# A change to a kernel

A Trainium2 kernel in raw Bass. Each change is traced through the code before it is run; then its result is given, and at the end why.

## The kernel

This version passes the check below. Parts that the changes do not touch are left out, as marked.

~~~python
from contextlib import ExitStack, contextmanager
import concourse.bass as bass
from concourse import mybir
F32 = mybir.dt.float32
F32R = mybir.dt.float32r
I32 = mybir.dt.int32
ALU = mybir.AluOpType
ACT = mybir.ActivationFunctionType
AX = mybir.AxisListType
P = 128
D = 256
DC = D // P
TOK = 128
PAIR = 2 * TOK
# ... lines 15 to 19 left out
    def sem(name):
        made.append(nc.alloc_semaphore(name=f"{tag}_{name}"))
        return made[-1]
# ... lines 23 to 27 left out
        self.eng, self.sem, self.n = eng, sem, 0
# ... lines 29 to 45 left out
def split_passes(hi_lo_a, hi_lo_b):
    (ah, al), (bh, bl) = hi_lo_a, hi_lo_b
    return ((ah, bh), (ah, bl), (al, bh))
# ... lines 49 to 58 left out
def cross_attention(nc, ident, gate, x_src, x_dst, ctxT, wqT, wkT, wvT, woT, bias, ln2, H, tag):
    B, _, S = ctxT.shape
    HD = wqT.shape[1]
    dh = HD // H
    C = HD // P
    HC = H // C
    G = H // 4
    SCALE = float(dh) ** -0.5
    NP = x_src.shape[0] // PAIR
# ... lines 68 to 77 stand in the diff
        wq_raw = sb("wq_raw", [P, DC, HD])
        wq = [sb("wq_hi", [P, DC, HD], F32R), sb("wq_lo", [P, DC, HD], F32R)]
        wo_raw = sb("wo_raw", [P, C, D])
        wo = [sb("wo_hi", [P, C, D], F32R), sb("wo_lo", [P, C, D], F32R)]
        wk = sb("wk", [P, DC, HD])
        wv = sb("wv", [P, DC, HD])
        cx = sb("cx", [P, DC, S])
# ... lines 85 to 87 left out
        kbias = sb("kbias", [P, C])
        vbias = sb("vbias", [S, HD])
        obias = sb("obias", [P, D])
        ln_sb = sb("ln_sb", [P, 2, DC])
        kt = sb("kt", [P, C, S])
        kt_part = [sb("kt_hi", [P, C, S], F32R), sb("kt_lo", [P, C, S], F32R)]
        kblk = [sb("kblk_hi", [P, C, HC, S], F32R), sb("kblk_lo", [P, C, HC, S], F32R)]
# ... lines 95 to 100 stand in the diff
        xn = sb("xn", [P, 2, 2, D])
        xt = sb("xt", [P, DC, PAIR])
        xt_part = [sb("xt_hi", [P, DC, PAIR], F32R), sb("xt_lo", [P, DC, PAIR], F32R)]
        qt = sb("qt", [P, C, PAIR])
        q_part = [sb("q_hi", [P, 2, C, PAIR], F32R), sb("q_lo", [P, 2, C, PAIR], F32R)]
        prob = sb("prob", [P, 2, H, S])
        negmax = sb("negmax", [P, H])
        rsum = sb("rsum", [P, 2, 2, H])
        rwide = sb("rwide", [P, 2, HD])
        pt = [sb("pt_hi", [P, 2, H, PAIR], F32R), sb("pt_lo", [P, 2, H, PAIR], F32R)]
# ... lines 111 to 116 left out
        ps_o = ctx.enter_context(nc.psum_tensor(f"{tag}_ps_o", [P, C, PAIR], F32))
        ps_m = ctx.enter_context(nc.psum_tensor(f"{tag}_ps_m", [P, 512 * max(1, C // 2)], F32))
        def diag(v):
            step = P + dh
            return [v[0:S, c * HC * P:c * HC * P + HC * step].rearrange("s (j w) -> s j w", w=step)[:, :, 0:dh]
                    for c in range(C)]
        s_w = [sem(f"w{i}") for i in range(6)]
# ... lines 124 to 133 stand in the diff
        qt_raw, q_hi, q_lo = sem("qt_raw"), sem("s_q_hi"), sem("s_q_lo")
        kt_raw, kt_hi, kt_lo, kb_hi, kb_lo = (sem(n) for n in ("s_kt", "s_kt_hi", "s_kt_lo", "s_kb_hi", "s_kb_lo"))
        vt_raw, v_hi, v_lo = sem("s_vt"), sem("s_v_hi"), sem("s_v_lo")
        d_sub, a_exp, d_r = sem("sub"), sem("exp"), sem("r")
        t_hi, t_lo = sem("t_hi"), sem("t_lo")
        r_wide, rt_copied = sem("r_wide"), sem("rt_copied")
        o_raw, o_hi, o_lo, d_fin = sem("o_raw"), sem("s_o_hi"), sem("s_o_lo"), sem("fin")
        own_v, own_a, own_p = sem("own_v"), sem("own_a"), sem("own_p")
        def batches(eng, body, own=None):
# ... lines 143 to 151 left out
        def _(sp):
            def load_x(n, at):
                sp.dma_start(x[:, at % RING, :, :], xs[n]).then_inc(x_in[at % RING], 16)
            def load_ctx(b):
                sp.dma_start(cx[:, :, :], ctxT[b].rearrange("(c p) s -> p c s", p=P)).then_inc(s_ctx, 16)
# ... lines 157 to 161 left out
            if bias:
                bq, bk, bv, bo = bias
                small += [(qbias[:, :], bq),
                          (kbias[:, :], bk),
                          (vbias[:, :], spread(bv.rearrange("(a n) -> a n", a=1), 0, S)),
                          (obias[:, :], spread(bo.rearrange("(a n) -> a n", a=1), 0, P))]
            if ln2:
# ... lines 169 to 204 stand in the diff
                pe.wait_ge(s_ctx, 16 * b + 16)
                for c in range(C):
                    for k in range(DC):
                        mm = pe.matmul(ps_m[:, c * S:(c + 1) * S], wk[:, k, c * P:(c + 1) * P], cx[:, k, :],
                                       start=k == 0, stop=k == DC - 1)
                mm.then_inc(e_k, 1)
            def v_proj():
                for k in range(DC):
                    mm = pe.matmul(ps_m[0:S, 0:HD], cx[:, k, :], wv[:, k, :], start=k == 0, stop=k == DC - 1)
                mm.then_inc(e_v, 1)
            def x_transpose(n, par):
                pe.wait_ge(ln_done, n + 1)
                for c in range(DC):
                    for t in range(2):
                        at = c * PAIR + t * TOK
                        mm = pe.transpose(ps_m[:, at:at + TOK], xn[:, par, t, c * P:(c + 1) * P], ident[:, :])
                mm.then_inc(e_xt, 1)
            def q_proj(n):
# ... lines 223 to 232 left out
            def scores(n, t, T):
                par = (t // 2) % 2
                cols = slice((t % 2) * TOK, (t % 2) * TOK + TOK)
                for g in range(G):
                    per = min(HC, 4)
                    for j in range(4 // per):
                        h = 4 * g + j * per
                        c = h // HC
                        for i, (a, kk) in enumerate(split_passes(q_part, kblk)):
                            mm = pe.matmul(ps_s[:, g, j * per * S:(j + 1) * per * S], a[:, par, c, cols],
# ... lines 243 to 251 stand in the diff
                    for j in range(4):
# ... lines 253 to 269 stand in the diff
                    for t in range(2):
                        at = c * PAIR + t * TOK
                        mm = pe.transpose(ps_m[:, at:at + TOK], rwide[:, t, c * P:(c + 1) * P], ident[:, :])
                mm.then_inc(e_rt, 1)
            def out_proj(n):
# ... lines 275 to 283 left out
                mm.then_inc(e_o, 1)
            pe.wait_ge(s_w[0], 16)
            k_proj(0, 0)
            pe.wait_ge(kt_raw, 1)
            pe.wait_ge(s_w[1], 16)
            v_proj()
            pe.wait_ge(vt_raw, 1)
            x_transpose(0, 0)
            pe.wait_ge(xt_raw, 1)
            pe.wait_ge(w_hi, 2)
            pe.wait_ge(w_lo, 2)
            q_proj(0)
# ... lines 296 to 353 stand in the diff
        def _(act):
            own = Own(act, own_a)
            def x_parts(n):
                act.wait_ge(e_xt, n + 1)
                if not (isinstance(n, int) and n == 0):
# ... lines 359 to 366 left out
                ins.then_inc(xt_raw, 1)
                act.wait_ge(xt_raw, n + 1)
# ... lines 369 to 371 left out
            def q_parts(n, par):
# ... lines 373 to 381 left out
                ins.then_inc(qt_raw, 1)
                act.wait_ge(qt_raw, n + 1)
                act.activation(q_part[0][:, par, :, :], qt[:, :, :], ACT.Copy).then_inc(q_hi, 1)
            def k_parts(b):
# ... lines 386 to 395 left out
                ins.then_inc(kt_raw, 1)
                act.wait_ge(kt_raw, b + 1)
                act.activation(kt_part[0][:, :, :], kt[:, :, :], ACT.Copy).then_inc(kt_hi, 1)
            def v_parts(b, n):
                act.wait_ge(vt_raw, b + 1)
                if n is not None:
                    act.wait_ge(e_pv, n)
# ... lines 403 to 410 stand in the diff
                                   ACT.Copy).then_inc(t_hi, 1)
            def exp(T, t):
                act.wait_ge(d_sub, T + 1)
# ... lines 414 to 423 stand in the diff
            if bias:
                own.step(act.activation(qbias[:, :], qbias[:, :], ACT.Copy, scale=SCALE))
            k_parts(0)
            act.wait_ge(s_zeros, 2)
            v_parts(0, None)
            for i, (hi, raw) in enumerate(((wq, wq_raw), (wo, wo_raw))):
                act.wait_ge(s_w[2 + i], 16)
                act.activation(hi[0][:, :, :], raw[:, :, :], ACT.Copy).then_inc(w_hi, 1)
            x_parts(0)
            q_parts(0, 0)
            def body(b, first):
# ... lines 435 to 467 stand in the diff
            own = Own(pool, own_p)
            own.link(pool.memset(one[:, :], 1.0))
            own.step(pool.memset(head_mask[:, :], 1.0))
            own.step(pool.affine_select(out=head_mask[:, :], in_=head_mask[:, :], compare_op=ALU.is_ge, fill=0.0,
# ... lines 472 to 498 stand in the diff
                                   ALU.subtract).then_inc(xt_lo, 1)
            def q_low(n, par):
                pool.wait_ge(q_hi, n + 1)
                pool.tensor_tensor(q_part[1][:, par, :, :], qt[:, :, :], q_part[0][:, par, :, :],
# ... lines 503 to 508 stand in the diff
                pool.wait_ge(d_r, 2 * n + t + 1)
                if not (isinstance(n, int) and n == 0):
                    pool.wait_ge(e_rt, n)
# ... lines 512 to 521 stand in the diff
                for c in range(C):
                    ins = pool.tensor_tensor(kblk[1][:, c, :, :], spread(kt_part[1][:, c, :].unsqueeze(1), 1, HC),
                                             spread(head_mask[:, :].unsqueeze(2), 2, S), ALU.mult)
                ins.then_inc(kb_lo, 1)
            def v_low(b):
                pool.wait_ge(v_hi, b + 1)
                for c, (hi, lo) in enumerate(zip(diag(vpad[0]), diag(vpad[1]))):
                    ins = pool.tensor_tensor(lo, vt[:, c * P:(c + 1) * P].rearrange("s (j w) -> s j w", w=dh),
# ... lines 530 to 567 stand in the diff
            own = Own(dve, own_v)
            def ln_stats(src, par, done):
                for t in range(2):
                    own.link(dve.bn_stats(stats[:, t, :], src[:, t, :]))
                own.wait()
                for t in range(2):
                    own.link(dve.bn_aggr(mv[:, par, t, :], stats[:, t, :]))
                own.wait()
                rsqrt_guess(own, dve, mv[:, par, :, 1], rs[:, par, 0, :], rs[:, par, 1, :], rs[:, par, 2, :])
                dve.tensor_scalar(rs[:, par, 2, :].bitcast(I32), rs[:, par, 2, :].bitcast(I32), -1, RSQRT_MAGIC,
                                  ALU.mult, ALU.add).then_inc(done, 1)
            def stats_1(n, par, at, times):
                dve.wait_ge(x_in[at], 16 * times)
                if not (isinstance(n, int) and n < 2):
                    dve.wait_ge(ln_done, n - 1)
                ln_stats(x[:, at, :, :], par, stat1)
            def stats_2(n, par):
# ... lines 585 to 590 stand in the diff
                    dve.wait_ge(v_lo, b)
                if bias:
                    dve.tensor_tensor(vt[:, :], ps_m[0:S, 0:HD], vbias[:, :], ALU.add).then_inc(vt_raw, 1)
                else:
                    dve.tensor_copy(vt[:, :], ps_m[0:S, 0:HD]).then_inc(vt_raw, 1)
# ... lines 596 to 603 left out
            sc = ps_s[:, :, 0:4 * S].rearrange("p g (h s) -> p g h s", h=4)
            def shift(T, t):
                dve.wait_ge(e_s, T + 1)
                own.step(dve.tensor_reduce(negmax[:, :].rearrange("p (g h) -> p g h", h=4), sc, AX.X, ALU.max,
                                           negate=True))
                if not (isinstance(T, int) and T < 2):
                    dve.wait_ge(e_t, G * (T - 1))
# ... lines 611 to 618 stand in the diff
                                      ps_t[0:S, g % 2, :].rearrange("s (h q) -> s h q", h=4),
                                      pt[0][0:S, par, 4 * g:4 * g + 4, cols], ALU.subtract).then_inc(t_lo, 1)
            def recip_sum(T, par, t):
# ... lines 622 to 624 left out
            def normalize(n):
                dve.wait_ge(e_pv, n + 1)
                dve.wait_ge(rt_copied, n + 1)
# ... lines 628 to 640 stand in the diff
            own.wait()
            dve.sem_inc(s_zeros, 1)
            stats_1(0, 0, 0, 1)
            for part in pt:
# ... lines 645 to 691 stand in the diff
        self.K = {"w1": w1T.shape[0] // P, "w2": w2T.shape[0] // P, "h1": h1T.shape[0] // P,
                  "h2": h2T.shape[0] // P, "w3": w3T.shape[0] // P}
        self.src = []
        self.at = {}
        col = 0
        for name, w in (("w1", w1T), ("w2", w2T), ("h1", h1T), ("h2", h2T), ("w3", w3T)):
            self.at[name] = (col, w.shape[1])
# ... lines 699 to 704 left out
    def chunk(self, w, name, k, a, b):
        at, width = self.at[name]
        return w[:, at + k * width + a:at + k * width + b]
def feed_forward(nc, ident, gate, x_src, x_dst, fw, w, scales, s3, exact, tag):
    BT = 4
    BLK = BT * TOK
    NB = x_src.shape[0] // BLK
    HC = fw.K["h1"]
    XR = 2
    xs = x_src.rearrange("(n t p) d -> n p t d", t=BT, p=P)
    xd = x_dst.rearrange("(n t p) d -> n p t d", t=BT, p=P)
    ADT = F32R if exact else F32
    PARTS = 2 if exact else 1
    U = 2 * HC
    with semaphores(nc, tag) as sem, ExitStack() as ctx:
        def sb(name, shape, dt=F32):
            return ctx.enter_context(nc.sbuf_tensor(f"{tag}_{name}", shape, dt))
        x = sb("x", [P, XR, BT, D])
        stats = sb("stats", [P, BT, 6])
        mv = sb("mv", [P, BT, 2])
        rs = sb("rs", [P, 4, BT])
        xn = sb("xn", [P, BT, D])
# ... lines 727 to 729 left out
        raw = sb("raw", [P, 2, BLK]) if exact else None
# ... lines 731 to 736 left out
        x_in = [sem(f"x_in{i}") for i in range(XR)]
        x_out = [sem(f"x_out{i}") for i in range(XR)]
        stat, ln, e_xt, xt_raw, xt_hi, xt_lo = (sem(n) for n in ("stat", "ln", "pe_xt", "xt_raw", "s_xt_hi", "s_xt_lo"))
# ... lines 740 to 745 left out
        def blocks(eng, body, own=None, end=NB // XR):
# ... lines 747 to 756 left out
        def _(sp):
            def load(b, at):
                sp.dma_start(x[:, at, :, :], xs[b]).then_inc(x_in[at], 16)
            def body(b, u, i, first, ahead=None):
                if not first:
                    sp.wait_ge(x_out[1 - u], 16 * (i + u))
                load(b + 1 if ahead is None else ahead, 1 - u)
                sp.wait_ge(d_y, 2 * b + 2)
                sp.dma_start(xd[b], x[:, u, :, :]).then_inc(x_out[u], 16)
# ... lines 766 to 770 left out
            for u in range(XR):
                sp.wait_ge(x_out[u], 16 * (NB // XR))
        @block.tensor
        def _(pe):
            def x_transpose(b):
# ... lines 776 to 779 left out
                mm.then_inc(e_xt, 1)
# ... lines 781 to 792 left out
            def body(b, u_, i_, first):
                for j in range(HC):
                    if j == 0:
                        pe.wait_ge(xt_hi if exact else xt_raw, b + 1)
# ... lines 797 to 803 left out
                for u in range(U):
# ... lines 805 to 808 left out
                    if u < HC:
                        ready = (lambda k: ((a_hi if exact else a_raw, HC * b + k + 1), (a_lo, HC * b + k + 1)))
                        product(ps[:, u % 4, :], "h1", u, ha, ready if u == 0 else None).then_inc(e_u, 1)
                    else:
                        ready = (lambda k: ((u_hi if exact else u_raw, U * b + k + 1), (u_lo, U * b + k + 1)))
                        product(ps[:, u % 4, :], "h2", u - HC, hb, ready if u == HC else None).then_inc(e_u, 1)
                pe.wait_ge(xt_raw, b + 1)
# ... lines 816 to 831 left out
        def _(act):
            own = Own(act, own_a)
            def x_out_of_psum(b):
                act.wait_ge(e_xt, b + 1)
                if exact:
                    if not (isinstance(b, int) and b == 0):
                        act.wait_ge(xt_lo, b)
                    act.activation(xt[:, :, :], ps_x[:, :, :], ACT.Copy).then_inc(xt_raw, 1)
                    act.wait_ge(xt_raw, b + 1)
                    act.activation(xt_part[0][:, :, :], xt[:, :, :], ACT.Copy).then_inc(xt_hi, 1)
                else:
                    act.activation(xt_part[0][:, :, :], ps_x[:, :, :], ACT.Copy).then_inc(xt_raw, 1)
            def a_high(b, j):
                if exact:
                    act.wait_ge(a_raw, HC * b + j + 1)
                    act.activation(ha[0][:, j, :], raw[:, j % 2, :], ACT.Copy).then_inc(a_hi, 1)
            x_out_of_psum(0)
            def body(b, u_, i_, first):
# ... lines 850 to 858 left out
                for u in range(U):
# ... lines 860 to 869 left out
                    act.activation(raw[:, u % 2, :], ps[:, u % 4, :], ACT.Gelu, scale=scale).then_inc(u_raw, 1)
                    act.wait_ge(u_raw, U * b + u + 1)
                    act.activation(dst, raw[:, u % 2, :], ACT.Copy).then_inc(u_hi, 1)
# ... lines 873 to 875 left out
        def _(pool):
            own = Own(pool, own_p)
            def layer_norm(b, at):
                pool.wait_ge(stat, b + 1)
                if not (isinstance(b, int) and b == 0):
                    pool.wait_ge(e_xt, b)
# ... lines 882 to 893 left out
            def body(b, u, i, first):
                layer_norm(b + 1, 1 - u)
                x_low(b + 1)
# ... lines 897 to 950 left out
def self_attention(nc, ident, gate, x_src, x_dst, wq_src, wk_src, wv_src, ws_src, wo_src, bo_src, B, H, topk):
    N = x_src.shape[0] // B
    NT = N // TOK
    KC = N // P
    HD = wq_src.shape[1]
# ... lines 956 to 980 left out
        assert slot not in AT
# ... lines 982 to 990 left out
    with semaphores(nc, "E") as sem, ExitStack() as ctx:
        def sb(name, shape, dt=F32):
            return ctx.enter_context(nc.sbuf_tensor(f"E_{name}", shape, dt))
        xp = sb("xp", [P, 2, 2, D])
        stats = sb("stats", [P, 2, 6])
        mv = sb("mv", [P, 2, 2, 2])
        rs = sb("rs", [P, 2, 4, 2])
        xn = sb("xn", [P, 2, 2, D])
# ... lines 999 to 1012 left out
        pt = [sb("pt_hi", [P, 2, KC, PAIR], F32R), sb("pt_lo", [P, 2, KC, PAIR], F32R)]
# ... lines 1014 to 1024 left out
        before, equal = (wwide[:, :, :, :].rearrange("p n t w -> p (n t w)")[:, i * NT * H * H:(i + 1) * NT * H * H]
                         .rearrange("p (t i j) -> p t i j", i=H, j=H) for i in range(2))
# ... lines 1027 to 1033 left out
        ps_o = ctx.enter_context(nc.psum_tensor("E_ps_o", [P, 2, PAIR], F32))
# ... lines 1035 to 1039 left out
        stat, ln = sem("stat"), sem("ln")
        c_hi, c_lo = sem("convert_hi"), sem("convert_lo")
        e_s, e_t, e_pv, e_m = sem("pe_s"), sem("pe_t"), sem("pe_pv"), sem("pe_item")
        m_act, m_dve = sem("item_act"), sem("item_dve")
        d_max, a_exp, t_hi, t_lo = sem("max"), sem("exp"), sem("t_hi"), sem("t_lo")
# ... lines 1045 to 1051 left out
        def batches(eng, body, own=None, waits=True):
# ... lines 1053 to 1107 left out
        def _(pe):
# ... lines 1109 to 1156 left out
            def x_transpose(q, done):
                pe.wait_ge(ln, done)
                for k in range(DC):
                    for t in range(2):
                        at = k * PAIR + t * TOK
# ... lines 1162 to 1170 left out
            def k_proj(n):
                for i, (k, (w, a)) in enumerate((k, x) for k in range(DC) for x in split_passes(wk, xt_part)):
                    mm = pe.matmul(ps_m[:, :], w[:, k, :], a[:, k, n * 512:(n + 1) * 512], start=i == 0,
                                   stop=i == 3 * DC - 1)
                return mm
            def q_proj(j, n):
                for i, (k, (w, a)) in enumerate((k, x) for k in range(DC) for x in split_passes(wq, xt_part)):
                    mm = pe.matmul(ps_m[:, :], w[:, k, j, :], a[:, k, n * 512:(n + 1) * 512], start=i == 0,
                                   stop=i == 3 * DC - 1)
                return mm
            def v_proj(n):
                for t in range(4):
                    cols = slice((4 * n + t) * TOK, (4 * n + t + 1) * TOK)
                    for i, (k, (a, w)) in enumerate((k, x) for k in range(DC) for x in split_passes(xt_part, wv)):
                        mm = pe.matmul(ps_m[:, t * P:(t + 1) * P], a[:, k, cols], w[:, k, :], start=i == 0,
                                       stop=i == 3 * DC - 1)
                return mm
# ... lines 1188 to 1194 left out
            def p_transpose(v, b):
                for g in range(2):
                    if v:
                        pe.wait_ge(t_lo, 2 * SLOTS * b + 2 * (v - 1) + g + 1)
                    for i in range(4):
                        at = (4 * g + i) * P
                        mm = pe.transpose(ps_t[:, g, i, :], prob[:, v % 2, at:at + P], ident[:, :])
                    mm.then_inc(e_t, 1)
# ... lines 1203 to 1310 left out
            def exp(v, b):
                act.wait_ge(d_max, SLOTS * b + v + 1)
                if v >= 2:
                    act.wait_ge(e_t, 2 * SLOTS * b + 2 * (v - 1))
                act.activation(prob[:, v % 2, :], ps_s[:, v % 2, :], ACT.Exp, bias=negmax[:, v % 4:v % 4 + 1],
                               scale=1.0, accum_out=den[:, head(v), v % NT:v % NT + 1]).then_inc(a_exp, 1)
            def prob_hi(v, b):
                u = v // 2
                if u >= 2 and v % 2 == 0:
                    act.wait_ge(e_pv, UNITS * b + u - 1)
                for g in range(2):
                    act.wait_ge(e_t, 2 * SLOTS * b + 2 * v + g + 1)
                    act.activation(pt[0][:, u % 2, 4 * g:4 * g + 4, (v % 2) * TOK:(v % 2 + 1) * TOK],
                                   ps_t[:, g, :, :], ACT.Copy).then_inc(t_hi, 1)
# ... lines 1325 to 1333 left out
            def out_hi(c, n, b):
                act.wait_ge(m_dve, DVE_M * b + count(READS_DVE, r_item(c, n) + 1))
                act.activation(o_part[0][:, c, n * 512:(n + 1) * 512], ot[:, n, :], ACT.Copy).then_inc(o_hi, 1)
# ... lines 1337 to 1388 left out
            def layer_norm(q, n, wait_xn):
                pool.wait_ge(stat, n + 1)
                wait_xn()
                newton(own, pool, rs[:, q % 2, 1, :], rs[:, q % 2, 2, :], rs[:, q % 2, 3, :])
                for t in range(2):
                    ins = pool.tensor_scalar(xn[:, q % 2, t, :], xp[:, q % 2, t, :], mv[:, q % 2, t, 0:1],
                                             rs[:, q % 2, 2, t:t + 1], ALU.subtract, ALU.mult)
                ins.then_inc(ln, 1)
# ... lines 1397 to 1401 left out
            def widen(c, n, b):
                pool.wait_ge(d_wgt, CP * b + c + 1)
                if c:
                    pool.wait_ge(e_m, M * b + r_item(c - 1, n) + 1)
                pool.tensor_tensor(wwide[:, n, :, :].rearrange("p t (j w) -> p t j w", j=2),
                                   spread(wgt[:, :, 4 * n:4 * n + 4].rearrange("p j t -> p t j").unsqueeze(3), 3, dh),
                                   one[:, :].unsqueeze(2).unsqueeze(3).broadcast_to([P, 4, 2, dh]),
                                   ALU.mult).then_inc(p_wide, 1)
# ... lines 1410 to 1481 left out
            def prob_lo(v, b):
                u = v // 2
                for g in range(2):
                    dve.wait_ge(t_hi, 2 * SLOTS * b + 2 * v + g + 1)
                    at = (slice(None), u % 2, slice(4 * g, 4 * g + 4), slice((v % 2) * TOK, (v % 2 + 1) * TOK))
                    dve.tensor_tensor(pt[1][at], ps_t[:, g, :, :], pt[0][at], ALU.subtract).then_inc(t_lo, 1)
# ... lines 1488 to 1555 left out
    RING = 4
# ... lines 1557 to 1605 left out
    with semaphores(nc, "G") as sem, nc.Block() as block:
# ... lines 1607 to 1630 left out
    with semaphores(nc, "S") as sem, nc.Block() as block:
# ... lines 1632 to 1649 left out
def gated_layers(nc, t, only=None):
    T = t["x"].shape[0]
# ... lines 1652 to 1674 left out
        for layer, src, dst in zip(layers, (t["x"], x1, x2, x3), (x1, x2, x3, t["out"])):
# ... lines 1676 to 1692 left out
        elif name in ("L0_xattn_bq", "L0_xattn_bk", "L1_xattn_ln_scale", "L1_xattn_ln_bias", "L0_ffn_w1_s",
                      "L0_ffn_w2_s", "L0_ffn_h1_s", "L0_ffn_h2_s"):
# ... lines 1695 to 1709 left out
~~~

## The check

Each version is built for the chip and then run in the instruction-level simulator with its race detector on. The run must end, and the outputs must be finite and agree with the reference within bounds. A version can fail by a data race, a semaphore race, a deadlock, NaN or inf, wrong values, a read of memory that it has not written, or a refusal by the build. The simulator fills memory that was never written with NaN and refuses most reads of bytes that still belong to an earlier tile. The race detector takes semaphore waits and drains, with what follows from them, as order. Queue order serves between TensorE's matmuls and transposes, except in the row-tile case below; on another engine it does not order a compute instruction's write after an earlier compute instruction's read, whatever the distance. It also counts as data races, when nothing orders them, two engines on one PSUM bank and 32-partition quadrant, reads included; two matmuls from different row tiles of one tiling mode into one bank and quadrant; and two Pool instructions in which different Q7 cores both read or both write the same 16 partitions, the cores being counted from each operand's start partition. A wait on an engine's compute instruction covers its earlier compute instructions. Most reads of SBUF or PSUM bytes last written under another tensor's name are refused, padding included.

## Change 1, to the kernel above

~~~diff
--- before.py
+++ after.py
@@ -68,10 +68,11 @@
     PB = NP // B
     TB = 2 * PB
     RING = 4
+    AHEAD = 3 if ln2 else 2
     QW = C * PAIR
     xs = x_src.rearrange("(n t p) d -> n p t d", t=2, p=P)
     xd = x_dst.rearrange("(n t p) d -> n p t d", t=2, p=P)
-    assert PB == RING and 4 * S <= 512
+    assert PB == RING and 4 * S <= 512 and H % 8 == 0
     with semaphores(nc, tag) as sem, ExitStack() as ctx:
         def sb(name, shape, dt=F32):
             return ctx.enter_context(nc.sbuf_tensor(f"{tag}_{name}", shape, dt))
@@ -95,6 +96,7 @@
         vt = sb("vt", [S, HD])
         vpad = [sb("vpad_hi", [P, H * P + P], F32R), sb("vpad_lo", [P, H * P + P], F32R)]
         x = sb("x", [P, RING, 2, D])
+        res = sb("res", [P, RING, 2, D])
         stats = sb("stats", [P, 2, 6])
         mv = sb("mv", [P, 2, 2, 2])
         rs = sb("rs", [P, 2, 4, 2])
@@ -124,10 +126,12 @@
         s_small = sem("small")
         s_ctx = sem("ctx")
         x_in = [sem(f"x_in{i}") for i in range(RING)]
+        r_in = [sem(f"r_in{i}") for i in range(RING)]
         x_out = [sem(f"x_out{i}") for i in range(RING)]
         s_const, s_zeros = sem("head_mask_made"), sem("vpad_zeroed")
         w_hi, w_lo, s_qb = sem("w_hi"), sem("w_lo"), sem("qb")
-        stat1, stat2, ln1, ln_done = sem("stat1"), sem("stat2"), sem("ln1"), sem("ln_done")
+        stat1, stat2, rs1, rs2, ln1, ln2_done = (sem(n) for n in ("stat1", "stat2", "rs1", "rs2", "ln1", "ln2_done"))
+        ln_done = ln2_done if ln2 else ln1
         e_xt, e_q, e_s, e_t, e_pv, e_rt, e_o, e_k, e_v = (sem(n) for n in (
             "pe_xt", "pe_q", "pe_s", "pe_t", "pe_pv", "pe_rt", "pe_o", "pe_k", "pe_v"))
         xt_raw, xt_hi, xt_lo = sem("xt_raw"), sem("s_xt_hi"), sem("s_xt_lo")
@@ -169,36 +173,35 @@
                 small += [(ln_sb[:, i, :], v) for i, v in enumerate(ln2)]
             for dst, src in small:
                 sp.dma_start(dst, src).then_inc(s_small, 16)
-            for n in range(1, RING - 1):
+            for n in range(1, AHEAD + 1):
                 load_x(n, n)
-            def body(b, first):
+            def store(n, p):
+                sp.wait_ge(d_fin, n + 1)
+                sp.dma_start(xd[n], res[:, p % RING, :, :]).then_inc(x_out[p % RING], 16)
+            def body(b, first, last=False):
                 for p in range(PB):
                     n = PB * b + p
-                    if p == 0:
+                    if p == 1:
                         sp.wait_ge(e_v, b + 1)
-                        if first or B > 1:
-                            load_ctx_next(b, first)
-                    if not (first and p == 0):
-                        sp.wait_ge(d_fin, n)
-                        sp.dma_start(xd[n - 1], x[:, (p - 1) % RING, :, :]).then_inc(x_out[(p - 1) % RING], 16)
-                        sp.wait_ge(x_out[(p - 1) % RING], 16 * (b + (1 if p else 0)))
-                    load_next(n, p)
-            def load_ctx_next(b, first):
-                sp.dma_start(cx[:, :, :], ctxT[b + 1].rearrange("(c p) s -> p c s", p=P)).then_inc(s_ctx, 16)
-            def load_next(n, p):
-                load_x(n + RING - 1, p - 1)
+                        load_ctx(0 if last else b + 1)
+                    if not first:
+                        sp.wait_ge(x_out[p], 16 * b)
+                    sp.dma_start(res[:, p, :, :], xs[n]).then_inc(r_in[p], 16)
+                    m = p + AHEAD + 1
+                    if not (first and m < RING):
+                        sp.wait_ge(ln1, n + AHEAD - 2)
+                    load_x(m - PB if last and m >= PB else n + AHEAD + 1, m)
+                    if not (first and p < 2):
+                        store(n - 2, p - 2)
             body(0, True)
             with sp.Fori(1, B - 1) as b:
                 body(b, False)
-            def load_ctx_next(b, first):
-                load_ctx(0)
-            def load_next(n, p):
-                load_x(n + RING - 1 if p == 0 else p - 1, p - 1)
-            body(B - 1, False)
-            sp.wait_ge(d_fin, NP)
-            sp.dma_start(xd[NP - 1], x[:, RING - 1, :, :]).then_inc(x_out[RING - 1], 16)
+            body(B - 1, False, True)
+            for n in (NP - 2, NP - 1):
+                store(n, n)
             for i in range(RING):
                 sp.wait_ge(x_out[i], 16 * B)
+                sp.wait_ge(x_in[i], 16 * len(range(i, NP + AHEAD + 1, RING)))
         @block.tensor
         def _(pe):
             def k_proj(b, t):
@@ -243,9 +246,9 @@
                                            kk[:, c, h % HC:h % HC + per, :],
                                            start=i == 0, stop=i == 2)
                 mm.then_inc(e_s, 1)
-            def p_transpose(T, t):
+            def p_transpose(T, t, half):
                 pe.wait_ge(a_exp, T + 1)
-                for g in range(G):
+                for g in range(G // 2 * half, G // 2 * (half + 1)):
                     u = G * T + g
                     if not (isinstance(u, int) and u < 2):
                         pe.wait_ge(t_lo, u - 1)
@@ -253,17 +256,18 @@
                         mm = pe.transpose(ps_t[0:S, g % 2, j * TOK:(j + 1) * TOK],
                                           prob[:, t % 2, 4 * g + j, :], ident[:, :])
                     mm.then_inc(e_t, 1)
-            def pv(n, par):
-                pe.wait_ge(t_lo, G * (2 * n + 2))
-                for c in range(C):
-                    i = 0
-                    for j in range(HC):
-                        h = c * HC + j
-                        for v, a in split_passes(vpad, pt):
-                            mm = pe.matmul(ps_o[:, c, :], v[:, h * P:(h + 1) * P], a[:, par, h, :],
-                                           start=i == 0, stop=i == 3 * HC - 1)
-                            i += 1
-                mm.then_inc(e_pv, 1)
+            def pv(n, par, part):
+                if part == 0:
+                    pe.wait_ge(t_lo, G * (2 * n + 1) + G // 2)
+                elif part == 2:
+                    pe.wait_ge(t_lo, G * (2 * n + 2))
+                for h in range(H // 4 * part, H // 4 * (part + 1)):
+                    c, j = divmod(h, HC)
+                    for i, (v, a) in enumerate(split_passes(vpad, pt)):
+                        mm = pe.matmul(ps_o[:, c, :], v[:, h * P:(h + 1) * P], a[:, par, h, :],
+                                       start=j == 0 and i == 0, stop=j == HC - 1 and i == 2)
+                if part == 3:
+                    mm.then_inc(e_pv, 1)
             def r_transpose(n):
                 pe.wait_ge(r_wide, 2 * n + 2)
                 for c in range(C):
@@ -296,58 +300,75 @@
             def body(b, first):
                 for p in range(PB):
                     n = PB * b + p
-                    lag = not (first and p == 0)
                     T = 2 * n
+                    one_before, two_before = not first or p >= 1, not first or p >= 2
+                    if one_before:
+                        p_transpose(T - 1, 1, 0)
                     if p == 0:
                         pe.wait_ge(kb_hi, b + 1)
                         pe.wait_ge(kb_lo, b + 1)
                     pe.wait_ge(q_hi, n + 1)
                     pe.wait_ge(q_lo, n + 1)
-                    if lag:
+                    if one_before:
                         pe.wait_ge(d_sub, T)
                     scores(n, 2 * p, T)
-                    if not lag:
-                        pe.wait_ge(qt_raw, 1)
-                    elif not (first and p == 1):
-                        pe.wait_ge(d_fin, n - 1)
+                    if p == 1 and not first:
+                        pe.wait_ge(vt_raw, b + 1)
+                    elif two_before:
+                        pe.wait_ge(rt_copied, n - 1)
+                    else:
+                        pe.wait_ge(qt_raw, n + 1)
                     x_transpose(n + 1, (p + 1) % 2)
-                    if lag:
-                        p_transpose(T - 1, 1)
-                        if not (first and p == 1):
+                    if one_before:
+                        if two_before:
                             pe.wait_ge(o_raw, n - 1)
                         if p == 1:
                             pe.wait_ge(v_hi, b + 1)
                             pe.wait_ge(v_lo, b + 1)
-                        pv(n - 1, (p - 1) % 2)
+                        pv(n - 1, (p - 1) % 2, 0)
+                        p_transpose(T - 1, 1, 1)
+                    if p == PB - 1:
                         pe.wait_ge(xt_raw, n + 2)
-                        r_transpose(n - 1)
-                        if p == 0:
-                            pe.wait_ge(rt_copied, n)
-                            v_proj()
+                        k_proj(b + 1, n)
+                    if one_before:
+                        pv(n - 1, (p - 1) % 2, 1)
+                    if two_before:
+                        if p == PB - 1:
+                            pe.wait_ge(kt_raw, b + 2)
+                        else:
+                            pe.wait_ge(xt_raw, n + 2)
+                        out_proj(n - 2)
+                    p_transpose(T, 0, 0)
                     pe.wait_ge(d_sub, T + 1)
                     scores(n, 2 * p + 1, T + 1)
-                    if not lag:
+                    if two_before:
+                        pe.wait_ge(d_fin, n - 1)
+                    else:
                         pe.wait_ge(xt_raw, n + 2)
-                    elif p == 0:
-                        pe.wait_ge(vt_raw, b + 1)
-                    else:
+                    q_proj(n + 1)
+                    if one_before:
+                        pv(n - 1, (p - 1) % 2, 2)
+                    p_transpose(T, 0, 1)
+                    if one_before:
+                        pe.wait_ge(qt_raw, n + 2)
+                        r_transpose(n - 1)
+                        pv(n - 1, (p - 1) % 2, 3)
+                    if p == 0 and not first:
                         pe.wait_ge(rt_copied, n)
-                    if p == PB - 1:
-                        k_proj(b + 1, n)
-                        pe.wait_ge(kt_raw, b + 2)
-                    q_proj(n + 1)
-                    p_transpose(T, 0)
-                    if lag:
-                        pe.wait_ge(qt_raw, n + 2)
-                        out_proj(n - 1)
+                        v_proj()
             batches(pe, body)
             n = NP
-            pe.wait_ge(qt_raw, n + 1)
-            p_transpose(2 * n - 1, 1)
+            p_transpose(2 * n - 1, 1, 0)
             pe.wait_ge(o_raw, n - 1)
-            pv(n - 1, (n - 1) % 2)
+            pv(n - 1, (n - 1) % 2, 0)
+            p_transpose(2 * n - 1, 1, 1)
+            pv(n - 1, (n - 1) % 2, 1)
+            pe.wait_ge(rt_copied, n - 1)
+            out_proj(n - 2)
+            pv(n - 1, (n - 1) % 2, 2)
             pe.wait_ge(d_fin, n - 1)
             r_transpose(n - 1)
+            pv(n - 1, (n - 1) % 2, 3)
             pe.wait_ge(rt_copied, n)
             out_proj(n - 1)
         @block.scalar
@@ -403,8 +424,8 @@
                 for c, dst in enumerate(diag(vpad[0])):
                     ins = act.activation(dst, vt[:, c * P:(c + 1) * P].rearrange("s (j w) -> s j w", w=dh), ACT.Copy)
                 ins.then_inc(v_hi, 1)
-            def prob_hi(T, par, t):
-                for g in range(G):
+            def prob_hi(T, par, t, half):
+                for g in range(G // 2 * half, G // 2 * (half + 1)):
                     act.wait_ge(e_t, G * T + g + 1)
                     dst = pt[0][0:S, par, 4 * g:4 * g + 4, t * TOK:(t + 1) * TOK]
                     act.activation(dst, ps_t[0:S, g % 2, :].rearrange("s (h q) -> s h q", h=4),
@@ -414,10 +435,14 @@
                 act.activation(prob[:, t, :, :], prob[:, t, :, :], ACT.Exp).then_inc(a_exp, 1)
             def rt_copy(n):
                 act.wait_ge(e_rt, n + 1)
+                if not (isinstance(n, int) and n == 0):
+                    act.wait_ge(o_raw, n)
                 act.activation(rt[:, :, :], ps_m[:, 0:QW].rearrange("p (c q) -> p c q", c=C),
                                ACT.Copy).then_inc(rt_copied, 1)
             def out_hi(n):
                 act.wait_ge(o_raw, n + 1)
+                if not (isinstance(n, int) and n == 0):
+                    act.wait_ge(e_o, n)
                 act.activation(o_part[0][:, :, :], ot[:, :, :], ACT.Copy).then_inc(o_hi, 1)
             if small_n := 16 * ((4 if bias else 0) + (2 if ln2 else 0)):
                 act.wait_ge(s_small, small_n)
@@ -435,33 +460,36 @@
                 for p in range(PB):
                     n = PB * b + p
                     T = 2 * n
-                    lag = not (first and p == 0)
+                    one_before, two_before = not first or p >= 1, not first or p >= 2
+                    if one_before:
+                        if not first or p >= 3:
+                            act.wait_ge(e_pv, n - 2)
+                        prob_hi(T - 1, (p - 1) % 2, 1, 0)
+                    if two_before:
+                        out_hi(n - 2)
                     x_parts(n + 1)
-                    if lag:
-                        if not (first and p == 1):
-                            act.wait_ge(e_pv, n - 1)
-                        prob_hi(T - 1, (p - 1) % 2, 1)
-                    exp(T, 0)
-                    if lag:
-                        rt_copy(n - 1)
-                        if p == 0:
-                            v_parts(b, n)
-                        if not (first and p == 1):
-                            act.wait_ge(e_o, n - 1)
-                        out_hi(n - 1)
+                    if one_before:
+                        prob_hi(T - 1, (p - 1) % 2, 1, 1)
                     if p == PB - 1:
                         k_parts(b + 1)
+                    exp(T, 0)
+                    if two_before:
+                        act.wait_ge(e_pv, n - 1)
+                    prob_hi(T, p % 2, 0, 0)
                     q_parts(n + 1, (p + 1) % 2)
-                    if not (first and p <= 1):
-                        act.wait_ge(e_pv, n - 1)
-                    prob_hi(T, p % 2, 0)
+                    prob_hi(T, p % 2, 0, 1)
+                    if one_before:
+                        rt_copy(n - 1)
                     exp(T + 1, 1)
+                    if p == 0 and not first:
+                        v_parts(b, n)
             own.clear()
             batches(act, body, own)
             n = NP
-            prob_hi(2 * n - 1, (n - 1) % 2, 1)
+            prob_hi(2 * n - 1, (n - 1) % 2, 1, 0)
+            out_hi(n - 2)
+            prob_hi(2 * n - 1, (n - 1) % 2, 1, 1)
             rt_copy(n - 1)
-            act.wait_ge(e_o, n - 1)
             out_hi(n - 1)
         @block.gpsimd
         def _(pool):
@@ -472,27 +500,10 @@
                                         base=0, pattern=[[-dh, HC]], channel_multiplier=1))
             pool.affine_select(out=head_mask[:, :], in_=head_mask[:, :], compare_op=ALU.is_ge, fill=0.0,
                                base=dh - 1, pattern=[[dh, HC]], channel_multiplier=-1).then_inc(s_const, 1)
-            def normed(n, par, at, final):
-                if final and not ln2 and not (isinstance(n, int) and n < 2):
-                    pool.wait_ge(e_xt, n - 1)
+            def root(n, par, stat, done):
+                pool.wait_ge(stat, n + 1)
                 newton(own, pool, rs[:, par, 1, :], rs[:, par, 2, :], rs[:, par, 3, :])
-                for t in range(2):
-                    src = xn[:, par, t, :] if final and ln2 else x[:, at, t, :]
-                    ins = pool.tensor_scalar(xn[:, par, t, :], src, mv[:, par, t, 0:1],
-                                             rs[:, par, 2, t:t + 1], ALU.subtract, ALU.mult)
-                ins.then_inc(ln_done if final else ln1, 1)
-            def layer_norm_1(n, par, at):
-                pool.wait_ge(stat1, n + 1)
-                if ln2 and not (isinstance(n, int) and n < 2):
-                    pool.wait_ge(e_xt, n - 1)
-                normed(n, par, at, not ln2)
-            def layer_norm_2(n, par, at):
-                if ln2:
-                    pool.wait_ge(stat2, n + 1)
-                    normed(n, par, at, True)
-            def low(part, raw, ready, n, done):
-                pool.wait_ge(ready, n + 1)
-                pool.tensor_tensor(part[1], raw, part[0], ALU.subtract).then_inc(done, 1)
+                pool.sem_inc(done, 1)
             def x_low(n):
                 pool.wait_ge(xt_hi, n + 1)
                 pool.tensor_tensor(xt_part[1][:, :, :], xt[:, :, :], xt_part[0][:, :, :],
@@ -503,6 +514,8 @@
                                    ALU.subtract).then_inc(q_lo, 1)
             def o_low(n):
                 pool.wait_ge(o_hi, n + 1)
+                if not (isinstance(n, int) and n == 0):
+                    pool.wait_ge(e_o, n)
                 pool.tensor_tensor(o_part[1][:, :, :], ot[:, :, :], o_part[0][:, :, :],
                                    ALU.subtract).then_inc(o_lo, 1)
             def widen(n, par, t):
@@ -512,10 +525,13 @@
                 pool.tensor_tensor(rwide[:, t, :].rearrange("p (h w) -> p h w", w=dh),
                                    spread(rsum[:, par, t, :].unsqueeze(2), 2, dh),
                                    one[:, :].unsqueeze(2).broadcast_to([P, H, dh]), ALU.mult).then_inc(r_wide, 1)
-            def k_low(b, T):
+            def k_low(b):
                 pool.wait_ge(kt_hi, b + 1)
+                if not (isinstance(b, int) and b == 0):
+                    pool.wait_ge(kb_lo, b)
                 pool.tensor_tensor(kt_part[1][:, :, :], kt[:, :, :], kt_part[0][:, :, :],
                                    ALU.subtract).then_inc(kt_lo, 1)
+            def k_block_low(b, T):
                 pool.wait_ge(kt_lo, b + 1)
                 if T is not None:
                     pool.wait_ge(e_s, T)
@@ -530,38 +546,43 @@
                                              hi, ALU.subtract)
                 ins.then_inc(v_lo, 1)
             pool.wait_ge(s_const, 1)
-            layer_norm_1(0, 0, 0)
-            k_low(0, None)
-            pool.wait_ge(s_zeros, 1)
+            root(0, 0, stat1, rs1)
+            k_low(0)
+            k_block_low(0, None)
             v_low(0)
-            layer_norm_2(0, 0, 0)
+            if ln2:
+                root(0, 0, stat2, rs2)
             x_low(0)
-            layer_norm_1(1, 1, 1)
+            root(1, 1, stat1, rs1)
+            if ln2:
+                root(1, 1, stat2, rs2)
             q_low(0, 0)
-            layer_norm_2(1, 1, 1)
+            if ln2:
+                root(2, 0, stat1, rs1)
             def body(b, first):
                 for p in range(PB):
                     n = PB * b + p
-                    lag = not (first and p == 0)
+                    one_before, two_before = not first or p >= 1, not first or p >= 2
+                    if two_before:
+                        o_low(n - 2)
                     x_low(n + 1)
-                    if lag:
+                    if one_before:
                         widen(n - 1, (p - 1) % 2, 1)
-                    if lag and p == 0:
+                    root(n + AHEAD, (p + AHEAD) % 2, stat1, rs1)
+                    if p == PB - 1:
+                        k_low(b + 1)
+                    q_low(n + 1, (p + 1) % 2)
+                    if p == PB - 1:
+                        k_block_low(b + 1, 2 * n + 2)
+                    widen(n, p % 2, 0)
+                    if ln2:
+                        root(n + 2, p % 2, stat2, rs2)
+                    if p == 0 and not first:
                         v_low(b)
-                    layer_norm_1(n + 2, p % 2, (p + 2) % RING)
-                    if lag:
-                        if not (first and p == 1):
-                            pool.wait_ge(e_o, n - 1)
-                        o_low(n - 1)
-                    if p == PB - 1:
-                        k_low(b + 1, 2 * n + 2)
-                    q_low(n + 1, (p + 1) % 2)
-                    widen(n, p % 2, 0)
-                    layer_norm_2(n + 2, p % 2, (p + 2) % RING)
             own.clear()
             batches(pool, body, own)
+            o_low(NP - 2)
             widen(NP - 1, (NP - 1) % 2, 1)
-            pool.wait_ge(e_o, NP - 1)
             o_low(NP - 1)
         @block.vector
         def _(dve):
@@ -585,6 +606,20 @@
                 if ln2:
                     dve.wait_ge(ln1, n + 1)
                     ln_stats(xn[:, par, :, :], par, stat2)
+            def layer_norm(n, par, at, ready, done):
+                dve.wait_ge(ready, n + 1)
+                if at is not None and not (isinstance(n, int) and n < 2):
+                    dve.wait_ge(e_xt, n - 1)
+                for t in range(2):
+                    src = xn[:, par, t, :] if at is None else x[:, at, t, :]
+                    ins = dve.tensor_scalar(xn[:, par, t, :], src, mv[:, par, t, 0:1],
+                                            rs[:, par, 2, t:t + 1], ALU.subtract, ALU.mult)
+                ins.then_inc(done, 1)
+            def layer_norm_1(n, par, at):
+                layer_norm(n, par, at, rs1, ln1)
+            def layer_norm_2(n, par):
+                if ln2:
+                    layer_norm(n, par, None, rs2, ln2_done)
             def v_bias(b):
                 dve.wait_ge(e_v, b + 1)
                 if not (isinstance(b, int) and b == 0):
@@ -611,8 +646,8 @@
                 dve.tensor_tensor(prob[:, t, :, :].rearrange("p (g h) s -> p g h s", h=4), sc,
                                   spread(negmax[:, :].rearrange("p (g h) -> p g h", h=4).unsqueeze(3), 3, S),
                                   ALU.add).then_inc(d_sub, 1)
-            def prob_lo(T, par, t):
-                for g in range(G):
+            def prob_lo(T, par, t, half):
+                for g in range(G // 2 * half, G // 2 * (half + 1)):
                     dve.wait_ge(t_hi, G * T + g + 1)
                     cols = slice(t * TOK, (t + 1) * TOK)
                     dve.tensor_tensor(pt[1][0:S, par, 4 * g:4 * g + 4, cols],
@@ -628,13 +663,14 @@
                 if not (isinstance(n, int) and n == 0):
                     dve.wait_ge(o_lo, n)
                 dve.tensor_tensor(ot[:, :, :], ps_o[:, :, :], rt[:, :, :], ALU.mult).then_inc(o_raw, 1)
-            def residual(n, at):
+            def residual(n, at, times):
                 dve.wait_ge(e_o, n + 1)
+                dve.wait_ge(r_in[at], 16 * times)
                 src = ps_m[:, 0:2 * D].rearrange("p (t d) -> p t d", t=2)
                 if bias:
                     own.step(dve.tensor_tensor(y[:, :, :], src, spread(obias[:, :].unsqueeze(1), 1, 2), ALU.add))
                     src = y[:, :, :]
-                dve.scalar_tensor_tensor(out=x[:, at, :, :], in0=src, scalar=gate, in1=x[:, at, :, :],
+                dve.scalar_tensor_tensor(out=res[:, at, :, :], in0=src, scalar=gate, in1=res[:, at, :, :],
                                          op0=ALU.mult, op1=ALU.add).then_inc(d_fin, 1)
             own.link(dve.memset(vpad[0][:, :].bitcast(F32), 0.0))
             own.link(dve.memset(vpad[1][:, :].bitcast(F32), 0.0))
@@ -645,47 +681,64 @@
                 own.link(dve.memset(part[S // 32 * 32:P, :, :, :].bitcast(F32), 0.0))
             own.wait()
             dve.sem_inc(s_zeros, 1)
+            layer_norm_1(0, 0, 0)
             dve.wait_ge(s_const, 1)
             k_block(0, None)
             if bias:
                 dve.wait_ge(s_small, 16 * 4)
             v_bias(0)
             stats_2(0, 0)
+            stats_1(1, 1, 1, 1)
+            layer_norm_2(0, 0)
             for i, (part, raw) in enumerate(((wq, wq_raw), (wo, wo_raw))):
                 dve.wait_ge(w_hi, i + 1)
                 dve.tensor_tensor(part[1][:, :, :], raw[:, :, :], part[0][:, :, :], ALU.subtract).then_inc(w_lo, 1)
-            stats_1(1, 1, 1, 1)
+            layer_norm_1(1, 1, 1)
             stats_2(1, 1)
+            layer_norm_2(1, 1)
+            if ln2:
+                stats_1(2, 0, 2, 1)
+                layer_norm_1(2, 0, 2)
             def body(b, first):
                 for p in range(PB):
                     n = PB * b + p
                     T = 2 * n
-                    lag = not (first and p == 0)
+                    m = p + AHEAD
+                    one_before, two_before = not first or p >= 1, not first or p >= 2
+                    if two_before:
+                        normalize(n - 2)
+                    if one_before:
+                        if not first or p >= 3:
+                            dve.wait_ge(e_pv, n - 2)
+                        prob_lo(T - 1, (p - 1) % 2, 1, 0)
                     shift(T, 0)
-                    if lag:
-                        if not (first and p == 1):
-                            dve.wait_ge(e_pv, n - 1)
-                        prob_lo(T - 1, (p - 1) % 2, 1)
+                    if one_before:
+                        prob_lo(T - 1, (p - 1) % 2, 1, 1)
                     recip_sum(T, p % 2, 0)
-                    stats_1(n + 2, p % 2, (p + 2) % RING, b + (1 if p < 2 else 2))
-                    if lag:
-                        normalize(n - 1)
-                        if p == 0:
-                            v_bias(b)
+                    stats_1(n + AHEAD, m % 2, m % RING, b + 1 + m // RING)
+                    stats_2(n + 2, p % 2)
+                    if two_before:
+                        residual(n - 2, (p - 2) % RING, b + p // 2)
+                        dve.wait_ge(e_pv, n - 1)
+                    prob_lo(T, p % 2, 0, 0)
                     shift(T + 1, 1)
                     if p == PB - 1:
                         k_block(b + 1, 2 * n + 2)
-                    prob_lo(T, p % 2, 0)
+                    prob_lo(T, p % 2, 0, 1)
+                    layer_norm_1(n + AHEAD, m % 2, m % RING)
+                    layer_norm_2(n + 2, p % 2)
                     recip_sum(T + 1, p % 2, 1)
-                    stats_2(n + 2, p % 2)
-                    if lag:
-                        residual(n - 1, (p - 1) % RING)
+                    if p == 0 and not first:
+                        v_bias(b)
             own.clear()
             batches(dve, body, own)
             n = NP
-            prob_lo(2 * n - 1, (n - 1) % 2, 1)
+            normalize(n - 2)
+            prob_lo(2 * n - 1, (n - 1) % 2, 1, 0)
+            prob_lo(2 * n - 1, (n - 1) % 2, 1, 1)
+            residual(n - 2, RING - 2, B)
             normalize(n - 1)
-            residual(n - 1, RING - 1)
+            residual(n - 1, RING - 1, B)
 WCH = 1024
 class FfnWeights:
     def __init__(self, w1T, w2T, h1T, h2T, w3T):
~~~

### Trace

**1. The hunks, in order.**
- Top: `AHEAD = 3 if ln2 else 2`; new assert `H % 8 == 0`.
- Buffer `res` [P, RING, 2, D]; semaphores `r_in[4]`, `rs1`, `rs2`, `ln2_done`; `ln_done` becomes an alias.
- SP: x loads run ahead, residual loads go into `res`, the store is two tiles late, context load moves to p == 1.
- PE: `p_transpose` in halves, `pv` in four parts, out_proj(n-2), new order of users of `ps_m`.
- - ACT: `prob_hi` in halves, the `e_o` wait moved into `out_hi`, `rt_copy` gains an `o_raw` wait, new order.
- Pool: `normed` replaced by `root`; `o_low` and `k_low` gain waits; `k_low` split.
- DVE: `layer_norm` moves here, `prob_lo` in halves, `residual` uses `res`.

**2. Space and shape.** `res` costs 4·2·256·4 = 8192 bytes per partition. H is not printed, so the assert cannot be evaluated; HD is not either, so the SBUF total cannot be formed. With H = 8, G = 2, each half is one group and each pv part two heads. The new DVE operands are SBUF fp32 with [P,1] scalars, and residual has one PSUM tensor input; the Trainium skill's PSUM page permits at most one for VectorE.

**3. x ring.** Does a load overwrite a tile still needed? AHEAD = 3: body n loads n+4 into slot p after `sp.wait_ge(ln1, n + AHEAD - 2)`, i.e. ln1 ≥ n+1, so tile n has been normalised. AHEAD = 2: n+3 replaces n-1, wait ln1 ≥ n; at n = 0, m = 3 is a fresh slot. Later reads of x are gone, since residual reads `res`. DVE waits `b + 1 + m // RING` loads: tile 4b+5 gives b+2, right. In the last batch `m - PB` reloads tiles 0 onward, and the total per slot is range(i, NP+AHEAD+1, 4), matching the final wait.

**4. res ring.** Load n waits x_out[p] ≥ 16b, the store of n-4. That store waits d_fin ≥ n-3, and residual(n-4) waited `r_in`. Residual(n-2) wants `b + p // 2`: p = 0 gives tile 4b-2, b loads; p = 2 gives tile 4b, b+1. The tail uses B. Each semaphore therefore has one transfer outstanding. Closed.

**5. Context.** Load b+1 waits e_v ≥ b+1 at p == 1; `v_proj` of batch b is at the end of PE body 4b (preamble for b = 0). k_proj(b+1) at p = 3 waits 16(b+1)+16. Loads number B+1 with the dummy, and the dummy k_proj waits 16B+16. While SP is held at n = 4b+1, DVE body 4b needs only tile 4b+AHEAD, issued by SP in body 4b-1 (or before the first body). No cycle.

**6. Layer norm hand-off.** `root` ends with a bare `pool.sem_inc(done, 1)`. Could it fire before newton completes? The body of `newton` is left out; the printed `layer_norm` of self_attention reads `rs[:, q % 2, 2, ...]` directly after newton, and the old `normed` did too, so newton must end with a completed own wait for those passing reads. The increment follows that wait.
stats_1(n+3) overwrites mv/rs of parity n+1: it waits ln_done ≥ n+2, layer_norm_2(n+1), issued in body n-1. stats_2(n+2) waits ln1 ≥ n+3. layer_norm_1(n+3) overwrites xn of n+1: it waits e_xt ≥ n+2, x_transpose(n+1). Without ln2 the numbers are ln1 ≥ n+1 and e_xt ≥ n+1. These close it.

**7. Preamble with ln2.** DVE layer_norm_1(0) needs root(0); then k_block, v_bias(0), stats_2(0), stats_1(1), layer_norm_2(0). The last needs Pool root(0, stat2), behind v_low(0), whose v_hi follows vt_raw and s_zeros = 2, both earlier on DVE. The dropped Pool wait on s_zeros is covered by v_hi. x_low(0) needs e_xt 1, from ln2_done 1. layer_norm_1(1) comes after `w_lo`. layer_norm_1(2) needs root(2) behind q_low(0), which needs q_proj(0) and w_lo = 2, already issued. It runs through.

**8. ps_m on PE, middle body.** x_transpose(n+1) follows r_transpose(n-2): rt_copied ≥ n-1. At p = 1 of a later batch it follows v_proj: vt_raw ≥ b+1. At n = 1 it follows q_proj(1): qt_raw ≥ 2. At p = 3 k_proj waits xt_raw n+2 and out_proj waits kt_raw b+2; otherwise out_proj waits xt_raw n+2. q_proj waits d_fin n-1, r_transpose qt_raw n+2, v_proj rt_copied n. In the tail: rt_copied NP-1, d_fin NP-1, rt_copied NP. Every reader, ACT or DVE, is finished before PE writes; no bank conflict.

**9. pt, ps_t, ps_o.** pv(n-1) part 0 waits t_lo ≥ G(2n-1)+G/2, which covers heads 0..H/2-1 of the second token tile and all of the first; part 2 waits 2Gn. prob_hi(T-1) reuses pt of n-3 under e_pv ≥ n-2; prob_hi(T) reuses n-2 under n-1; DVE repeats both. In the tail, e_pv ≥ NP-2 was already waited.
Do part boundaries break accumulation? `start=j == 0 and i == 0` occurs once per c, and the interleaved PE writes go to other PSUM tensors. Two c chunks share a bank, but the earlier one is complete before the next start clears bits. ps_o is reused after o_raw ≥ n-1.

**10. rt, ot, o_part, rsum, rwide, y.** rt_copy(n-1) waits o_raw ≥ n-1, so normalize(n-2) has read rt. normalize(n-2) waits o_lo ≥ n-2. out_hi and o_low wait e_o for the previous tile. recip_sum(T) overwrites rsum of n-2 after normalize's rt_copied ≥ n-1, hence e_rt and both widens of n-2. `widen` waits e_rt. y is rewritten after e_o n-1, which PE issued after d_fin n-2.

**11. V and K blocks.** v_parts waits e_pv ≥ n, so pv(4b-1) is done with old vpad; pv(4b) at p = 1 waits v_hi and v_lo b+1. k_block and k_block_low wait e_s 2n+2; next scores wait kb_hi, kb_lo. Waits in the omitted lines of `k_parts` and `k_block` are not visible, though k_parts only moved within the body.

**12. Cycles, n = 5 (T = 10).** PE transposes half of T = 9; ACT prob_hi, DVE prob_lo after normalize(3), whose e_pv 4 came in body 4. PE scores(10), x_transpose(6) (ln_done 7 from DVE body 4), pv part 0, second half. ACT out_hi(3), x_parts(6), prob_hi half 1, exp(10). PE out_proj(3) gets o_hi, o_lo 4; DVE residual(3) raises d_fin to 4, which q_proj(6) wants. DVE prob_lo(10, half 0) needs ACT prob_hi after e_t; PE half 1 needs at most half 0's t_lo. q_parts, r_transpose(4) (r_wide 10 from Pool's widen), rt_copy, exp(11). Pool's widen(5,0) waits e_rt 5, and that PE point waits on none of the layer norms behind it. At p = 0, v_proj waits rt_copied, then v_bias, v_parts, v_low: forward only. The tail follows the same order.

**13. Weighing.** No fault stands. The riskiest access is layer_norm_1(n+3) over xn and mv, three tiles ahead; it is closed by `dve.wait_ge(e_xt, n - 1)` and the ln_done wait in stats_1. What remains is unprinted, such as H, the `own` bookkeeping, SBUF total and the waits in the omitted lines of `k_parts` and `k_block`. The forecast is a pass.

Verdict before the run: it passes the check (chance of passing: 85 in 100).

### Result

The version passed the check.

## Why change 1 passed

A near version deadlocked:

~~~text
DeadlockException: Deadlock detected!
simulate(): machine quiescent with 13 timeline(s) still parked — deadlock:
  Core 0: ACT waits for DVE, DVE waits for PL, PL waits for ACT.
  The program has branches, so an instruction said to be still to come may never run.
  Core 0: ACT is stuck at I-11221 (EventSemaphore, just before kernel.py:425): C_s_vt (Sem151) is 1 and must be >= 2. DVE I-12661 (TensorCopy, kernel.py:630) would add 1, but comes 5 instructions after I-12653, where DVE is stuck.
  Core 0: DVE is stuck at I-12653 (TensorScalarPtr, kernel.py:615): C_rs2 (Sem128) is 6 and must be >= 7. PL I-11935 (EventSemaphore, just before kernel.py:519) woul
~~~

From that version to this one:

~~~diff
--- before.py
+++ after.py
@@ -576,8 +576,8 @@
                         k_block_low(b + 1, 2 * n + 2)
                     widen(n, p % 2, 0)
+                    if ln2:
+                        root(n + 2, p % 2, stat2, rs2)
                     if p == 0 and not first:
                         v_low(b)
-                    if ln2:
-                        root(n + 2, p % 2, stat2, rs2)
             own.clear()
             batches(pool, body, own)
~~~

The easiest place to break is the batch turn, p == 0 and not first, with `ln2`. There four engines pass V along: PE `v_proj`, DVE `v_bias`, ACT `v_parts`, Pool `v_low`. On DVE, `v_bias(b)` now stands behind `layer_norm_2(n + 2, p % 2)`, which waits `rs2` for n + 3. Only Pool's `root(n + 2, p % 2, stat2, rs2)` raises that count. The passing code issues this root before `v_low(b)`, so DVE can proceed to `v_bias`.

The near version put `v_low(b)` first. At n = 4, b = 1, Pool's `v_low` waits `v_hi` 2. ACT must supply it but waits `vt_raw` 2 in `v_parts`. DVE would supply that after `layer_norm_2(6)`, which needs `rs2` 7, still behind `v_low` on Pool.

The message prints this: `C_s_vt` is 1 and must be 2, with DVE I-12661 coming after I-12653; `C_rs2` is 6 and must be 7; "DVE waits for PL, PL waits for ACT". The Pool entry is cut, so `v_hi` as its wait is likely, from the code. The deciding rule comes from code and message: each engine issues its stream in order, and a wait holds what follows. The rest is supported by the pass and by the waits the trace lists.

On a chip. No chip run of this version is shown, and a pass in the simulator leaves that open.

The trace in hindsight. The forecast was right. The deciding place is touched in step 12, "then v_bias, v_parts, v_low: forward only". That is true, but the hand run used n = 5, where p = 1. The p = 0 trip was asserted, and the order of `root(n + 2, p % 2, stat2, rs2)` before `v_low(b)`, which makes it true, was not named. Step 13 ranked another access as riskiest.

Step 6 inferred the end of `newton` from its callers, and step 11 left waits in `k_parts` and `k_block` open; both rested on left-out lines. The pass settles for the simulator that H, space, the `own` bookkeeping and those waits raise no failure.

To carry over. When work such as a layer norm moves between engines, run the batch-turn trip by hand. List each engine's order there, and check that an increment needed before a hand-off chain is issued ahead of the wait that ends that chain.
